# A change to a kernel

A Trainium2 kernel in raw Bass. Each change is traced through the code before it is run; then its result is given, and at the end why.

## The inputs

From the reference program:

~~~python
kernel_name = 'mk_macaron_d1_jaxref_r8_10ee32'
_drawn_inputs = setup_inputs
def setup_inputs(seed: int=0):
    np.random.seed(seed)
    _w = jnp.asarray
    def _L0_attn_setup():
        import jax, jax.numpy as jnp
        import numpy as np
        HEADS = 16
        DIM_HEAD = 64
        B, T, C = (4, 256, 128)
        def apply_rope(x):
            d = x.shape[-1]
            seq_len = x.shape[1]
            inv_freq = 1.0 / 10000.0 ** (jnp.arange(0, d, 2, dtype=jnp.float32) / d)
            pos = jnp.arange(seq_len, dtype=jnp.float32)
            ang = pos[:, None] * inv_freq[None, :]
            sin = jnp.sin(ang)[None]
            cos = jnp.cos(ang)[None]
            x1, x2 = (x[..., 0::2], x[..., 1::2])
            rot = jnp.stack([x1 * cos - x2 * sin, x1 * sin + x2 * cos], axis=-1)
            return rot.reshape(x.shape)
        key = jax.random.key(seed)
        ks = jax.random.split(key, 6)
        inner = HEADS * DIM_HEAD
        w = 0.02
        return {'x': jax.random.normal(ks[0], (B, T, C), dtype=jnp.float32), 'Wq': jax.random.normal(ks[1], (C, inner), dtype=jnp.float32) * w, 'Wk': jax.random.normal(ks[2], (C, inner), dtype=jnp.float32) * w, 'Wv': jax.random.normal(ks[3], (C, inner), dtype=jnp.float32) * w, 'Wo': jax.random.normal(ks[4], (inner, C), dtype=jnp.float32) * w, 'bo': jnp.zeros((C,), dtype=jnp.float32)}
    _L0_attn_in = _L0_attn_setup()
    def _L0_ffn_setup():
        import jax, jax.numpy as jnp
        import numpy as np
        B, S, D = (4, 256, 128)
        E, F = (8, 512)
        key = jax.random.key(seed)
        ks = jax.random.split(key, 5)
        x = jax.random.normal(ks[0], (B, S, D), dtype=jnp.float32)
        switch_w = jax.random.normal(ks[1], (D, E), dtype=jnp.float32) * D ** (-0.5)
        switch_b = jnp.zeros((E,), dtype=jnp.float32)
        w1 = jax.random.normal(ks[2], (E, D, F), dtype=jnp.float32) * D ** (-0.5)
        b1 = jnp.zeros((E, F), dtype=jnp.float32)
        w2 = jax.random.normal(ks[3], (E, F, D), dtype=jnp.float32) * F ** (-0.5)
        b2 = jnp.zeros((E, D), dtype=jnp.float32)
        return {'x': x, 'switch_w': switch_w, 'switch_b': switch_b, 'w1': w1, 'b1': b1, 'w2': w2, 'b2': b2}
    _L0_ffn_in = _L0_ffn_setup()
    _d = {'L0_attn_x': _L0_attn_in['x'], 'L0_attn_Wq': _L0_attn_in['Wq'], 'L0_attn_Wk': _L0_attn_in['Wk'], 'L0_attn_Wv': _L0_attn_in['Wv'], 'L0_attn_Wo': _L0_attn_in['Wo'], 'L0_attn_bo': _L0_attn_in['bo'], 'L0_ffn_switch_w': _L0_ffn_in['switch_w'], 'L0_ffn_switch_b': _L0_ffn_in['switch_b'], 'L0_ffn_w1': _L0_ffn_in['w1'], 'L0_ffn_b1': _L0_ffn_in['b1'], 'L0_ffn_w2': _L0_ffn_in['w2'], 'L0_ffn_b2': _L0_ffn_in['b2']}
    _x0 = _d['L0_attn_x']
    _d['L0_attn_x'] = jax.random.normal(jax.random.fold_in(jax.random.key(seed), 1), (8, 512, 128), dtype=_x0.dtype)
    del _x0
    return _d
def setup_inputs(seed=0):
    import zlib
    import numpy as np
    out = dict(_drawn_inputs(seed))
    spreads = {'L0_attn_bo': (0.0, 0.1),
     'L0_ffn_switch_b': (0.0, 0.1),
     'L0_ffn_b1': (0.0, 0.297),
     'L0_ffn_b2': (0.0, 0.1)}
    factors = {'L0_attn_Wq': 8.0, 'L0_attn_Wk': 8.0, 'L0_attn_Wv': 3.143, 'L0_attn_Wo': 2.935}
    for name, (base, spread) in spreads.items():
        noise = np.random.default_rng([zlib.crc32(name.encode()), seed]).standard_normal(out[name].shape)
        drawn = base * np.exp(spread * noise) if base else spread * noise
        out[name] = jnp.asarray(drawn.astype(out[name].dtype))
    for name, factor in factors.items():
        out[name] = (out[name] * factor).astype(out[name].dtype)
    return out
~~~

## The kernel

This version passes the check below. Parts that the changes do not touch are left out, as marked.

~~~python
from contextlib import ExitStack
import numpy as np
import concourse.bass as bass
from concourse import mybir
B, T, D = 8, 512, 128
TILE = 128
NJ = T // TILE
N = B * T
HEADS, DH = 16, 64
PAIRS = HEADS // 2
EX, F = 8, 512
FC = F // 128
RING = 8
SLOTS = -(-(N // TILE + EX - 1) // RING) * RING
REGION = N + TILE
SPARE = SLOTS - N // TILE
# ... lines 17 to 22 stand in the diff
NG = 2 * len(SUPER)
def macaron_kernel(nc, x, wq, wk, wv, wo, bo, sw, sb_, w1, b1, w2, b2,
                   c_ident, c_mask, c_upper, c_rope, c_small, c_slots, out):
    f32, f32r, bf16, i32 = mybir.dt.float32, mybir.dt.float32r, mybir.dt.bfloat16, mybir.dt.int32
    ALU, ACT, AX = mybir.AluOpType, mybir.ActivationFunctionType, mybir.AxisListType
    ds = bass.ds
    ctx = ExitStack()
    with ctx:
        def sb(name, shape, dt=f32):
            return ctx.enter_context(nc.sbuf_tensor(name, shape, dt))
        def sem(name):
            return ctx.enter_context(nc.semaphore(name))
        region = nc.dram_tensor("routed_rows", [ROWS, ROW], f32).ap()
        x1 = nc.dram_tensor("x_after_ffn1", [N, D], f32).ap()
        ident = sb("ident", [128, 128])
# ... lines 38 to 42 left out
        rope = sb("rope", [128, 4, T])
        small = sb("small", [128, 2, NJ, EX])
        sbias = sb("sbias", [128, NJ, EX])
        slot_c = sb("slot_c", [1, SLOTS + SLOTS * EX + EX * EX + EX * 32])
        tokens = sb("tokens", [128, N // TILE], i32)
        bo_bc = sb("bo_bc", [128, D])
        swt = sb("swt", [128, EX])
        w1s = sb("w1s", [128, 2, EX * F], f32r)
        w2s = sb("w2s", [128, EX, FC, D])
        b1s = sb("b1s", [2, EX * F], f32r)
        b2s = sb("b2s", [2, EX * D], f32r)
# ... lines 54 to 64 stand in the diff
        var = sb("var", [128, NJ])
        rstd = sb("rstd", [128, NJ])
        mhalf = sb("mhalf", [128, NJ])
        xT = sb("xT", [128, T])
# ... lines 69 to 74 left out
        first = sb("first", [128, NJ])
        oh = sb("oh", [128, NJ, EX])
        ohb = sb("ohb", [128, NJ, EX], bf16)
        ohsum = sb("ohsum", [128, EX])
        cum = sb("cum", [128, EX])
# ... lines 80 to 86 stand in the diff
        ends = sb("ends", [1, EX])
        skip = sb("skip", [1, EX])
# ... lines 89 to 93 left out
        QT = [sb(f"qT{i}", [128, T]) for i in range(2)]
        KT = [sb(f"kT{i}", [128, T]) for i in range(2)]
        cosq, sinq, cosk, sink = [sb(n, [128, T]) for n in ("x_cosq", "x_sinq", "x_cosk", "x_sink")]
        P = [sb(f"P{i}", [128, 512]) for i in range(3)]
        ge, ge2 = [P[i][0:1, 0:SLOTS * EX].rearrange("p (s e) -> p s e", e=EX) for i in range(2)]
        cmp32 = P[2][0:1, 0:EX * 32].rearrange("p (e s) -> p e s", s=32)
        PT = [sb(f"PT{i}", [128, 512]) for i in range(2)]
        V = [sb(f"V{i}", [128, NJ, 128]) for i in range(2)]
        O = [sb(f"O{i}", [128, NJ, 2, DH]) for i in range(2)]
# ... lines 103 to 108 stand in the diff
        flatV = [t[:, :, :].rearrange("p j d -> p (j d)") for t in V]
        flatO = [t[:, :, :, :].rearrange("p j h d -> p (j h d)") for t in O]
        XS = [t[:, 0:ROW] for t in (*QT, *KT, sinq, cosk, *flatV)]
# ... lines 112 to 115 left out
        OUT = [OT[:, 128 * i:128 * i + 128] for i in range(4)]
# ... lines 117 to 137 stand in the diff
            "proj_q", "proj_k", "proj_v", "q_read", "k_read", "v_read", "q_parts", "k_parts", "q_roped", "k_roped")]
        s_S, s_max, s_exp, s_T, s_pt, s_av, s_norm, s_ot, s_ote, s_wo, s_x2, s_bo = [sem("a_" + n) for n in (
            "scores", "max", "exp", "PT", "PT_out", "AV", "norm", "OT", "OT_out", "wo", "x2", "bo")]
        def wait(e, s, v):
            if not isinstance(v, int) or v > 0:
                e.wait_ge(s, v)
        def wait_here(e, s, v):
            wait(e, s, v)
            e.sem_inc(tick, 1)
# ... lines 147 to 150 left out
        for w, dst, k in ((wq, wqk, 0), (wk, wqk, 2), (wv, wvs, 0)):
            for h in range(2):
                cols = slice(512 * h, 512 * h + 512)
                chunks.append((w[:, cols], dst[:, k, cols], dst[:, k + 1, cols]))
# ... lines 155 to 176 stand in the diff
            last.then_inc(done, 1)
        def act_xT(e, n, bankT):
            e.wait_ge(r_t, n + 1)
            wait(e, r_lg, n)
            nc.scalar.activation(xT[:, :], bankT[:, :], ACT.Copy).then_inc(r_xt, 1)
        def pe_logits(e, n, bankL):
            e.wait_ge(r_xt, n + 1)
            for j in range(NJ):
                last = nc.tensor.matmul(bankL[:, EX * j:EX * j + EX], xT[:, 128 * j:128 * j + 128], swt[:, :],
                                        start=True, stop=True)
            last.then_inc(r_lg, 1)
        def dve_route(e, n, bankL):
# ... lines 189 to 205 left out
            V_.tensor_copy(cumb[:, :], cum[:, :]).then_inc(r_oh, 1)
        def act_exp(e, n):
            e.wait_ge(r_d, n + 1)
            nc.scalar.activation(lexp[:, :, :], ldiff[:, :, :], ACT.Exp).then_inc(r_ex, 1)
        def pe_rank(e, n, bankR):
            e.wait_ge(r_oh, n + 1)
            R = bankR[:, 0:NJ * EX]
            nc.tensor.matmul(R, onesb[:, :], cumb[:, :].unsqueeze(1).broadcast_to([128, NJ, EX]), start=True, stop=False)
            for j in range(NJ - 1):
                nc.tensor.matmul(bankR[:, EX * (j + 1):NJ * EX], onesb[:, :],
                                 ohb[:, j:j + 1, :].broadcast_to([128, NJ - 1 - j, EX]), start=False, stop=False)
            nc.tensor.matmul(R, upperb[:, :], ohb[:, :, :], start=False, stop=True).then_inc(r_rk, 1)
# ... lines 218 to 224 stand in the diff
            V_.tensor_tensor(cum[:, :], cum[:, :], ohsum[:, :], ALU.add)
            V_.drain()
            V_.tensor_reduce(posf[:, :], rk[:, :, :], AX.X, ALU.add)
            e.wait_ge(r_ex, n + 1)
# ... lines 229 to 234 left out
            V_.tensor_copy(pos[par][:, :], posf[:, :]).then_inc(r_pos, 1)
        def pool_scatter(e, n, par):
            wait_here(e, r_pos, n + 1)
            for j in range(NJ):
                nc.gpsimd.indirect_dma_start(region, bass.IndirectOffsetOnAxis(ap=pos[par][:, j:j + 1], axis=0),
                                             PL[par][:, j, :], None).then_inc(r_sc[par], 16)
# ... lines 241 to 243 left out
        def dve_table(e, k):
# ... lines 245 to 273 left out
            V_.tensor_tensor(sl_r[:, :], sl_r[:, :], jota, ALU.add)
            V_.tensor_copy(slot_expert[:, :], sl_e[:, :])
            V_.drain()
# ... lines 277 to 283 stand in the diff
                e.dma_start(region[ds(row, TILE), :], pad[:, :]).then_inc(r_pad, 16)
        def stepped(engine, step, lag):
            for j in range(RING):
# ... lines 287 to 292 left out
        def tile_at(j, lo=0):
            return not isinstance(j, int) or lo <= j < SLOTS
        def uses(k, j, ring):
            return j // ring + (k * (SLOTS // ring) + 1)
        def expert_of(engine, j):
            return engine.value_load(slot_expert[0:1, ds(j, 1)], min_val=0, max_val=EX - 1)
        def experts_sp(e, k):
            e.wait_ge(r_pad, 16 * EX * (k + 1))
            if k == 0:
                e.wait_ge(spare_st, 16 * SPARE)
            def step(j, s):
                wait_here(e, e_o, k * SLOTS + j - (RING - 1))
                row = nc.sync.value_load(slot_row[0:1, ds(j, 1)], min_val=0, max_val=ROWS - TILE)
                e.dma_start(XS[s], region[ds(row, TILE), :]).then_inc(e_ld[s], 16)
            stepped(nc.sync, step, 0)
        def experts_pe(e, k):
            J = k * SLOTS
            def tx(j, s):
# ... lines 311 to 318 stand in the diff
                hi, lo = w1s[:, 0, ds(ex * F, F)], w1s[:, 1, ds(ex * F, F)]
# ... lines 320 to 322 left out
                nc.tensor.matmul(bS[s][:, :], onesr[:, :], b1s[:, ds(ex * F, F)], start=False, stop=True).then_inc(e_h, 1)
            def hidden_T(j, s):
                e.wait_ge(e_g, J + j + 1)
                wait(e, e_ge, J + j - 1)
                for c in range(FC):
# ... lines 328 to 335 stand in the diff
                    nc.tensor.matmul(bY[:, 0:D], GT[s % 4][:, 128 * c:128 * c + 128],
# ... lines 337 to 351 stand in the diff
            def split(j, s):
                e.wait_ge(e_tx, J + j + 1)
                wait(e, e_h, J + j - 1)
                nc.vector.tensor_copy(XH[s % 2][:, :], bJ[:, 0:128])
                nc.vector.drain()
                nc.vector.tensor_tensor(XL[s % 2][:, :], bJ[:, 0:128], XH[s % 2][:, :], ALU.subtract).then_inc(e_xs, 1)
            def last(j, s):
# ... lines 359 to 362 left out
                nc.vector.scalar_tensor_tensor(OUT[s % 4], bY[:, 0:D], XS[s][:, GATE:GATE + 1], XS[s][:, XX:XX + D],
                                               ALU.mult, ALU.add).then_inc(e_o, 1)
# ... lines 365 to 406 left out
        def idx(b, p):
            return b * PAIRS + p
# ... lines 409 to 415 stand in the diff
            nc.tensor.matmul(bJ[:, :], W[:, o, :], xTb[:, 1, :], start=False, stop=False)
            nc.tensor.matmul(bJ[:, :], W[:, o + 1, :], xTb[:, 0, :], start=False, stop=True)\
                .then_inc(s_pq if which == "q" else s_pk, 1)
        def pe_proj_v(pair):
            hi, lo = wvs[:, 0, ds(pair * 128, 128)], wvs[:, 1, ds(pair * 128, 128)]
            for j in range(NJ):
                o_, c = bJ[:, 128 * j:128 * j + 128], slice(128 * j, 128 * j + 128)
                nc.tensor.matmul(o_, xTb[:, 0, c], hi, start=True, stop=False)
                nc.tensor.matmul(o_, xTb[:, 0, c], lo, start=False, stop=False)
                last = nc.tensor.matmul(o_, xTb[:, 1, c], hi, start=False, stop=True)
            last.then_inc(s_pv, 1)
        def pe_scores(e, i, par, g):
# ... lines 428 to 433 left out
            S = bS[g % 3]
# ... lines 435 to 440 left out
        def pe_PT(e, i, g):
# ... lines 442 to 445 left out
            for c in range(w):
                last = nc.tensor.transpose(bT[g % 2][:, 128 * c:128 * c + 128], P[g % 3][:, 128 * c:128 * c + 128], ident[:, :])
            last.then_inc(s_T, 1)
        def pe_AV(e, i, par, g):
            G_ = i * NG + g
            e.wait_ge(s_pt, G_ + 1)
            if g == 0:
                e.wait_ge(s_vr, i + 1)
                wait(e, s_norm, i)
            hh = g // 3
            for qt, c0, nb in SUPER[g % 3]:
                u = 4 * hh + qt
                for kb in range(nb):
                    last = nc.tensor.matmul(bO[:, DH * u:DH * u + DH], PT[g % 2][:, c0 + 128 * kb:c0 + 128 * kb + 128],
                                            V[par][:, kb, DH * hh:DH * hh + DH], start=(kb == 0), stop=(kb == nb - 1))
# ... lines 461 to 467 stand in the diff
        def pe_Wo(e, i, pair, batch, final):
            e.wait_ge(s_ote, i + 1)
            first_ = isinstance(pair, int) and pair == 0
            if first_:
                wait(e, s_x2, batch)
            for j in range(NJ):
                last = nc.tensor.matmul(bY[:, 128 * j:128 * j + 128], OT[:, 128 * j:128 * j + 128],
# ... lines 475 to 530 stand in the diff
            pe_proj_v(0)
            pe_scores(e, 0, 0, 0)
# ... lines 533 to 541 stand in the diff
            e.wait_ge(r_oh, B + 8)
            pe_rank(e, B + 7, bJ)
        def dve_max(e, i, par, g):
            e.wait_ge(s_S, i * NG + g + 1)
            for qt, c0, nb in SUPER[g % 3]:
                u = 4 * (g // 3) + qt
                last = nc.vector.tensor_reduce(nmax[par][:, u:u + 1], bS[g % 3][:, c0:c0 + 128 * nb], AX.X, ALU.max, negate=True)
            last.then_inc(s_max, 1)
        swap = [c ^ 1 for c in range(32)]
        def dve_rope(e, n, which):
            done, free, read, parts = (s_pq, s_qt, s_qr, s_qv) if which == "q" else (s_pk, s_kt, s_kr, s_kv)
            C_, S_, o = (cosq, sinq, 0) if which == "q" else (cosk, sink, 2)
            e.wait_ge(done, n + 1)
            wait(e, free, n)
            nc.vector.tensor_tensor(C_[:, :], bJ[:, :], rope[:, o, :], ALU.mult)
            nc.vector.stream_shuffle(S_[:, :], bJ[:, :], mask=swap).then_inc(read, 1)
            e.wait_ge(read, n + 1)
            nc.vector.tensor_tensor(S_[:, :], S_[:, :], rope[:, o + 1, :], ALU.mult).then_inc(parts, 1)
        def dve_x2(e, b1_):
            e.wait_ge(s_wo, b1_ * PAIRS)
            e.wait_ge(s_bo, b1_)
# ... lines 563 to 569 stand in the diff
                nc.vector.reciprocal(rinv[:, :], rsum[par][:, :])
# ... lines 571 to 575 left out
            def body(b, p, s, peeled):
# ... lines 577 to 607 stand in the diff
            def exps(i, par, g):
                G_ = i * NG + g
                e.wait_ge(s_max, G_ + 1)
                wait(e, s_T, G_ - 2)
                for qt, c0, nb in SUPER[g % 3]:
                    u = 4 * (g // 3) + qt
                    last = nc.scalar.activation(P[g % 3][:, c0:c0 + 128 * nb], bS[g % 3][:, c0:c0 + 128 * nb], ACT.Exp,
                                                bias=nmax[par][:, u:u + 1], accum_out=rsum[par][:, u:u + 1])
                last.then_inc(s_exp, 1)
            def pt_out(i, g):
                G_ = i * NG + g
                e.wait_ge(s_T, G_ + 1)
                wait(e, s_av, G_ - 1)
                w = 128 * sum(nb for _, _, nb in SUPER[g % 3])
                nc.scalar.activation(PT[g % 2][:, 0:w], bT[g % 2][:, 0:w], ACT.Copy).then_inc(s_pt, 1)
            def v_out(n, par):
                e.wait_ge(s_pv, n + 1)
                wait(e, s_av, (n - 1) * NG)
                nc.scalar.activation(V[par][:, :, :], bJ[:, :].rearrange("p (j d) -> p j d", j=NJ), ACT.Copy).then_inc(s_vr, 1)
            def ot_out(i):
# ... lines 628 to 654 stand in the diff
            ot_out(B * PAIRS - 1)
            act_xT(e, B + 7, bJ)
            act_exp(e, B + 7)
        def pool_attention(e):
            def add(n, par, which):
                parts, done, dst, C_, S_ = (s_qv, s_qt, QT, cosq, sinq) if which == "q" else (s_kv, s_kt, KT, cosk, sink)
# ... lines 661 to 741 stand in the diff
        @block.scalar
        def _(act):
# ... lines 744 to 749 left out
            def high(c):
                act.wait_ge(raw_ld[c % 2], 16 * (c // 2 + 1))
                nc.scalar.activation(chunks[c][1], raw[c % 2][:, :], ACT.Copy).then_inc(raw_hi, 1)
                if c + 1 >= 2 and c + 1 < NCH:
                    act.wait_ge(raw_lo, c)
                    act.dma_start(raw[(c + 1) % 2][:, :], chunks[c + 1][0]).then_inc(raw_ld[(c + 1) % 2], 16)
            act.wait_ge(w2_ld, 64)
            nc.scalar.activation(bias_hl[:, 0, :], bias_raw[:, :], ACT.Copy).then_inc(bias_hi, 1)
            high(0)
            for b in range(B):
                act_xT(act, b, bJ)
                act_exp(act, b)
                if b < NCH - 1:
                    high(b + 1)
            for c in range(B + 1, NCH):
# ... lines 765 to 773 stand in the diff
            all_meet(act, 3)
        @block.gpsimd
        def _(pool):
# ... lines 777 to 783 left out
            nc.gpsimd.dma_start(identb[:, :], c_ident).then_inc(bias_ld, 16)
# ... lines 785 to 792 left out
                nc.gpsimd.dma_start(b2s[r:r + 1, :].rearrange("o (a c) -> o a c", c=8).bitcast(f32), bias_hl[:, r, 32:40].bitcast(f32)).then_inc(bias_ld, 16)
# ... lines 794 to 811 stand in the diff
            all_meet(pool, 3)
# ... lines 813 to 839 stand in the diff
            all_meet(dve, 2)
            experts_dve(dve, 1)
# ... lines 842 to 854 stand in the diff
            pe.wait_ge(r_tab, 1)
            pe.wait_ge(raw_lo, EX)
# ... lines 857 to 867 stand in the diff
            all_meet(pe, 2)
# ... lines 869 to 872 left out
def _constants():
# ... lines 874 to 880 left out
    rope = np.stack([cos * scale, sin * scale, cos, sin], 1).astype(f)
    e = np.arange(EX, dtype=f)
    small = np.zeros((128, 2, NJ, EX), f)
# ... lines 884 to 913 left out
~~~

## The check

Each version is built for the chip and then run in the instruction-level simulator with its race detector on. The run must end, and the outputs must be finite and agree with the reference within bounds. A version can fail by a data race, a semaphore race, a deadlock, NaN or inf, wrong values, a read of memory that it has not written, or a refusal by the build. The simulator fills memory that was never written with NaN and refuses most reads of bytes that still belong to an earlier tile.

## Change 1, to the kernel above

~~~diff
--- before.py
+++ after.py
@@ -17,6 +17,7 @@
 ROWS = EX * REGION + SPARE * TILE
 XN, XX, GATE, TOK, ROW = 0, D, 2 * D, 2 * D + 1, 2 * D + 2
 NOWHERE = 1 << 20
+NPL = 4
 EPS = 1e-5
 MASKED = -1e30
 SUPER = [[(3, 0, 4)], [(0, 0, 1), (2, 128, 3)], [(1, 0, 2)]]
@@ -54,11 +55,10 @@
         wqk = sb("wqk", [128, 4, HEADS * DH], f32r)
         wvs = sb("wvs", [128, 2, HEADS * DH], f32r)
         wos = sb("wos", [128, PAIRS, D])
-        xnT = sb("xnT", [128, 2, N], f32r)
         raw = [sb(f"raw{i}", [128, 512]) for i in range(2)]
         bias_hl = sb("bias_hl", [128, 2, 40], f32r)
         bias_raw = sb("bias_raw", [128, 40])
-        PL = [sb(f"payload{i}", [128, NJ, ROW]) for i in range(2)]
+        PL = [sb(f"payload{i}", [128, NJ, ROW]) for i in range(NPL)]
         pad = sb("pad", [128, ROW])
         stats = sb("stats", [128, NJ, 6])
         mv = sb("mv", [128, NJ, 2])
@@ -80,7 +80,7 @@
         cumb = sb("cumb", [128, EX], bf16)
         rk = sb("rk", [128, NJ, EX])
         posf = sb("posf", [128, NJ])
-        pos = [sb(f"pos{i}", [128, NJ], i32) for i in range(2)]
+        pos = [sb(f"pos{i}", [128, NJ], i32) for i in range(NPL)]
         cnt = sb("cnt", [1, EX])
         tiles_e = sb("tiles_e", [1, EX])
         tri = sb("tri", [1, EX, EX])
@@ -103,6 +103,7 @@
         OT = sb("OT", [128, T])
         WS = [sb(f"WS{i}", [128, 4, 128], f32r) for i in range(2)]
         xTb = sb("xTb", [128, 2, T], f32r)
+        xTn = sb("xTn", [128, 2, T], f32r)
         nmax = [sb(f"nmax{i}", [128, 8]) for i in range(2)]
         rsum = [sb(f"rsum{i}", [128, 8]) for i in range(2)]
         rinv = sb("rinv", [128, 8])
@@ -117,21 +118,22 @@
         out_tok = [sb(f"out_tok{i}", [128, 1], i32) for i in range(4)]
         bank = [ctx.enter_context(nc.psum_tensor(f"bank{i}", [128, 512], f32)) for i in range(8)]
         bS, bT, bJ, bO, bY = bank[0:3], bank[3:5], bank[5], bank[6], bank[7]
-        c_ld, raw_ld0, raw_ld1, raw_hi, raw_lo = [sem(n) for n in (
-            "consts_loaded", "raw_loaded0", "raw_loaded1", "raw_high", "raw_low")]
+        c_ld, c_ld2, raw_ld0, raw_ld1, raw_hi, raw_lo = [sem(n) for n in (
+            "consts_loaded", "late_consts_loaded", "raw_loaded0", "raw_loaded1", "raw_high", "raw_low")]
         raw_ld = [raw_ld0, raw_ld1]
         prep, bias_hi, bias_lo, bias_ld, w2_ld = [sem(n) for n in (
             "prep", "bias_high", "bias_low", "bias_rows", "w2_loaded")]
         spare_st = sem("spare_rows_stored")
-        x_ld = [sem("x_loaded0"), sem("x_loaded1")]
-        r_sc = [sem("rows_scattered0"), sem("rows_scattered1")]
-        r_var, r_rstd, r_xn, r_t, r_xt, r_lg, r_d, r_ex, r_oh, r_rk, r_pos, r_cnt, r_tab, r_pad = [sem("router_" + n) for n in (
-            "var", "rstd", "normed", "transposed", "xT", "logits", "diff", "exp", "onehot", "rank", "pos", "counts", "table", "padded")]
+        x_ld = [sem(f"x_loaded{i}") for i in range(NPL)]
+        r_sc = [sem(f"rows_scattered{i}") for i in range(NPL)]
+        r_var, r_rstd, r_xn, r_t, r_xt, r_lg, r_d, r_ex, r_oh, r_rk, r_rkr, r_pos, r_cnt, r_tab, r_pad = [sem("router_" + n) for n in (
+            "var", "rstd", "normed", "transposed", "xT", "logits", "diff", "exp", "onehot", "rank", "rank_read", "pos", "counts", "table", "padded")]
         e_ld = [sem(f"tile_loaded{i}") for i in range(RING)]
         e_sc = [sem(f"tile_scattered{i}") for i in range(4)]
         e_tx, e_xs, e_h, e_g, e_gt, e_ge, e_y, e_o = [sem("expert_" + n) for n in (
             "xT", "xsplit", "hidden", "gelu", "hiddenT", "hiddenT_out", "y", "out")]
-        l_t, l_hi, l_lo = [sem("ln_" + n) for n in ("transposed", "high", "low")]
+        l_var, l_rstd, l_xn, l_t, l_hi, l_lo = [sem("ln_" + n) for n in (
+            "var", "rstd", "normed", "transposed", "high", "low")]
         ws_ld = [sem("ws_loaded0"), sem("ws_loaded1")]
         xb_ld, tick, phase = sem("xTb_loaded"), sem("tick"), sem("phase")
         s_pq, s_pk, s_pv, s_qr, s_kr, s_vr, s_qv, s_kv, s_qt, s_kt = [sem("a_" + n) for n in (
@@ -155,22 +157,24 @@
         NCH = len(chunks)
         def xrows(src, b):
             return src.rearrange("(b j p) d -> b p j d", p=TILE, j=NJ)[ds(b, 1)].rearrange("o p j d -> p (o j) d")
-        def pool_rstd(e, m):
-            e.wait_ge(r_var, m + 1)
-            nc.gpsimd.tensor_tensor(rstd[:, :], var[:, :], mhalf[:, :], ALU.pow).then_inc(r_rstd, 1)
-        def dve_norm(e, m, par):
+        for_router, for_attention = (r_var, r_rstd, r_xn), (l_var, l_rstd, l_xn)
+        def pool_rstd(e, m, use):
+            e.wait_ge(use[0], m + 1)
+            nc.gpsimd.tensor_tensor(rstd[:, :], var[:, :], mhalf[:, :], ALU.pow).then_inc(use[1], 1)
+        def dve_stats(par, use):
             for j in range(NJ):
                 nc.vector.bn_stats(stats[:, j, :], PL[par][:, j, XX:XX + D])
             nc.vector.drain()
             for j in range(NJ):
                 nc.vector.bn_aggr(mv[:, j, :], stats[:, j, :])
             nc.vector.drain()
-            nc.vector.tensor_scalar(var[:, :], mv[:, :, 1], EPS, None, ALU.add).then_inc(r_var, 1)
-            e.wait_ge(r_rstd, m + 1)
+            nc.vector.tensor_scalar(var[:, :], mv[:, :, 1], EPS, None, ALU.add).then_inc(use[0], 1)
+        def dve_norm(e, m, par, use):
+            e.wait_ge(use[1], m + 1)
             for j in range(NJ):
                 last = nc.vector.tensor_scalar(PL[par][:, j, XN:XN + D], PL[par][:, j, XX:XX + D],
                                                mv[:, j, 0:1], rstd[:, j:j + 1], ALU.subtract, ALU.mult)
-            last.then_inc(r_xn, 1)
+            last.then_inc(use[2], 1)
         def pe_norm_T(par, bankT, done):
             for j in range(NJ):
                 last = nc.tensor.transpose(bankT[:, 128 * j:128 * j + 128], PL[par][:, j, XN:XN + D], ident[:, :])
@@ -218,7 +222,8 @@
         def dve_position(e, n, b, par, bankR):
             V_ = nc.vector
             e.wait_ge(r_rk, n + 1)
-            V_.tensor_tensor(rk[:, :, :], bankR[:, 0:NJ * EX].rearrange("p (j e) -> p j e", j=NJ), small[:, 1], ALU.add)
+            V_.tensor_tensor(rk[:, :, :], bankR[:, 0:NJ * EX].rearrange("p (j e) -> p j e", j=NJ), small[:, 1], ALU.add)\
+                .then_inc(r_rkr, 1)
             V_.tensor_reduce(ohsum[:, :], oh[:, :, :].rearrange("p j e -> p e j"), AX.X, ALU.add)
             V_.drain()
             V_.tensor_tensor(rk[:, :, :], rk[:, :, :], oh[:, :, :], ALU.mult)
@@ -277,7 +282,7 @@
             V_.tensor_copy(slot_row[:, :], sl_r[:, :]).then_inc(r_tab, 1)
         def sp_pads(e, k, scattered):
             e.wait_ge(r_tab, k + 1)
-            for par in range(2):
+            for par in range(NPL):
                 wait(e, r_sc[par], scattered[par])
             for x_ in range(EX):
                 row = nc.sync.value_load(pad_row[0:1, x_:x_ + 1], min_val=0, max_val=EX * REGION - TILE)
@@ -311,8 +316,7 @@
                 e.wait_ge(e_ld[s], 16 * uses(k, j, RING))
                 wait(e, e_xs, J + j)
                 nc.tensor.transpose(bJ[:, 0:128], XS[s][:, XN:XN + D], ident[:, :]).then_inc(e_tx, 1)
-            def hidden(j, s):
-                ex = expert_of(nc.tensor, j)
+            def hidden(j, s, ex):
                 e.wait_ge(e_xs, J + j + 1)
                 wait(e, e_g, J + j - 1)
                 s = s % 2
@@ -328,8 +332,7 @@
                     last = nc.tensor.transpose(bT[s % 2][:, 128 * c:128 * c + 128], G[s % 4][:, 128 * c:128 * c + 128],
                                                ident[:, :])
                 last.then_inc(e_gt, 1)
-            def down(j, s):
-                ex = expert_of(nc.tensor, j)
+            def down(j, s, ex):
                 e.wait_ge(e_ge, J + j + 1)
                 wait(e, e_o, J + j)
                 for c in range(FC):
@@ -337,15 +340,21 @@
                                      w2s[:, ds(ex, 1), c, :].rearrange("p o d -> p (o d)"), start=(c == 0), stop=False)
                 nc.tensor.matmul(bY[:, 0:D], onesr[:, :], b2s[:, ds(ex * D, D)], start=False, stop=True).then_inc(e_y, 1)
             tx(0, 0)
+            ahead = {}
             def step(j, s):
+                ex = expert_of(nc.tensor, j) if s == 0 and tile_at(j) else ahead.get("hidden")
                 if not isinstance(j, int) or j + 1 < SLOTS:
                     tx(j + 1, (s + 1) % RING)
                 if tile_at(j):
-                    hidden(j, s)
+                    hidden(j, s, ex)
+                if s < RING - 1 and tile_at(j + 1):
+                    ahead["hidden"] = expert_of(nc.tensor, j + 1)
+                if tile_at(j - 2):
+                    ex = expert_of(nc.tensor, j - 2)
                 if tile_at(j - 1):
                     hidden_T(j - 1, (s - 1) % RING)
                 if tile_at(j - 2):
-                    down(j - 2, (s - 2) % RING)
+                    down(j - 2, (s - 2) % RING, ex)
             stepped(nc.tensor, step, 2)
         def experts_dve(e, k):
             J = k * SLOTS
@@ -409,7 +418,7 @@
         def pe_proj(e, n, which, par, xbatch):
             if which == "q":
                 e.wait_ge(ws_ld[par], (n - par) * 8 + 16)
-                e.wait_ge(xb_ld, xbatch * 16)
+                e.wait_ge(xb_ld, (xbatch + 1) * 16)
             o = 0 if which == "q" else 2
             W = WS[par]
             nc.tensor.matmul(bJ[:, :], W[:, o, :], xTb[:, 0, :], start=True, stop=False)
@@ -461,7 +470,6 @@
             last.then_inc(s_av, 1)
         def pe_OT(e, i, par):
             e.wait_ge(s_norm, i + 1)
-            e.wait_ge(s_vr, i + 2)
             for j in range(NJ):
                 last = nc.tensor.transpose(bJ[:, 128 * j:128 * j + 128], O[par][:, j, :, :].rearrange("p h d -> p (h d)"), ident[:, :])
             last.then_inc(s_ot, 1)
@@ -475,56 +483,71 @@
                                         wos[:, ds(pair, 1), :].rearrange("p o d -> p (o d)"),
                                         start=(first_ and j == 0), stop=final, skip_group_check=True)
             last.then_inc(s_wo, 1)
+        def pe_prepare(e, m):
+            e.wait_ge(l_xn, m + 1)
+            pe_norm_T(1, bJ, l_t)
         def pe_attention(e):
             def body(b, p, s, peeled):
                 i = idx(b, p)
                 n = i + 1
                 par, npar = s, 1 - s
-                started = not (isinstance(b, int) and peeled and s == 0)
-                after = peeled and not isinstance(b, int)
+                first = isinstance(b, int) and peeled and s == 0
+                router = peeled and s == 1 and not isinstance(b, int)
                 pe_scores(e, i, par, 2)
                 pe_PT(e, i, 0)
-                if started:
-                    pe_OT(e, i - 1, npar)
+                if peeled and s == 1:
+                    e.wait_ge(l_lo, b + 2)
+                elif first:
+                    e.wait_ge(s_vr, 1)
+                else:
+                    e.wait_ge(s_ote, i - 1)
+                pe_proj(e, n, "q", npar, b + (p + 1) // PAIRS)
                 pe_scores(e, i, par, 3)
                 pe_PT(e, i, 1)
                 pe_AV(e, i, par, 0)
-                if started:
-                    if s == 0:
-                        if after:
-                            pe_Wo(e, i - 1, PAIRS - 1, b, True)
-                        else:
-                            pe_Wo(e, i - 1, p - 1, b, False)
-                    else:
-                        pe_Wo(e, i - 1, 0 if peeled else p - 1, b, False)
-                if after and s == 1:
-                    pe_rank(e, b + 7, bJ)
-                    e.wait_ge(r_pos, b + 8)
-                pe_proj(e, n, "q", npar, (b + (p + 1) // PAIRS) + 1)
+                e.wait_ge(s_qr, n + 1)
+                pe_proj(e, n, "k", npar, None)
                 pe_scores(e, i, par, 4)
                 pe_PT(e, i, 2)
                 pe_AV(e, i, par, 1)
-                e.wait_ge(s_qr, n + 1)
-                pe_proj(e, n, "k", npar, None)
+                e.wait_ge(s_kr, n + 1)
+                pe_proj_v((p + 1) % PAIRS)
                 pe_scores(e, i, par, 5)
+                if not first:
+                    e.wait_ge(s_vr, n + 1)
+                    pe_OT(e, i - 1, npar)
                 pe_PT(e, i, 3)
                 pe_AV(e, i, par, 2)
-                e.wait_ge(s_kr, n + 1)
-                if after and s == 0:
-                    e.wait_ge(r_xn, 8 + 8 + b)
+                if router:
+                    e.wait_ge(r_xn, b + 8)
+                    e.wait_ge(s_ote, i)
                     pe_norm_T(0, bJ, r_t)
                 pe_scores(e, n, npar, 0)
                 pe_PT(e, i, 4)
                 pe_AV(e, i, par, 3)
-                if after and s == 0:
+                if router:
                     pe_logits(e, b + 7, bJ)
-                    e.wait_ge(r_oh, b + 8)
+                if peeled and s == 0:
+                    if not first:
+                        e.wait_ge(s_ote, i)
+                    else:
+                        e.wait_ge(s_vr, n + 1)
+                    pe_prepare(e, b + 1)
                 pe_scores(e, n, npar, 1)
                 pe_PT(e, i, 5)
                 pe_AV(e, i, par, 4)
-                pe_proj_v((p + 1) % PAIRS)
+                if not first:
+                    if peeled and s == 0:
+                        pe_Wo(e, i - 1, PAIRS - 1, b, True)
+                    else:
+                        pe_Wo(e, i - 1, 0 if peeled else p - 1, b, False)
                 pe_AV(e, i, par, 5)
-            pe_proj(e, 0, "q", 0, 1)
+                if router:
+                    pe_rank(e, b + 7, bJ)
+                    wait_here(e, r_rkr, b + 8)
+            pe_prepare(e, 0)
+            e.wait_ge(l_lo, 1)
+            pe_proj(e, 0, "q", 0, 0)
             e.wait_ge(s_qr, 1)
             pe_proj(e, 0, "k", 0, None)
             e.wait_ge(s_kr, 1)
@@ -533,9 +556,10 @@
             pe_scores(e, 0, 0, 1)
             attention(nc.tensor, body)
             i = B * PAIRS - 1
+            e.wait_ge(s_ote, i)
             pe_OT(e, i, 1)
             pe_Wo(e, i, PAIRS - 1, B, True)
-            e.wait_ge(r_xn, 8 + 8 + B)
+            e.wait_ge(r_xn, 8 + B)
             e.wait_ge(s_ote, i + 1)
             pe_norm_T(0, bJ, r_t)
             pe_logits(e, B + 7, bJ)
@@ -563,7 +587,10 @@
             x_ = PL[0][:, :, XX:XX + D]
             nc.vector.tensor_tensor(x_, bY[:, :].rearrange("p (j d) -> p j d", j=NJ), x_, ALU.add).then_inc(s_x2, 1)
             nc.vector.drain()
-            dve_norm(e, 15 + b1_, 0)
+            dve_stats(0, for_router)
+        def dve_low(e, m):
+            e.wait_ge(l_hi, m + 1)
+            nc.vector.tensor_tensor(xTn[:, 1, :], bJ[:, :], xTn[:, 0, :], ALU.subtract).then_inc(l_lo, 1)
         def dve_attention(e):
             def norm(i, par):
                 e.wait_ge(s_av, i * NG + NG)
@@ -577,31 +604,43 @@
                 i = idx(b, p)
                 n = i + 1
                 par, npar = s, 1 - s
-                after = peeled and not isinstance(b, int)
-                if after and s == 1:
-                    dve_max(e, i, par, 2)
-                    dve_max(e, i, par, 3)
-                    dve_position(e, b + 7, b - 1, 0, bJ)
-                else:
-                    dve_max(e, i, par, 2)
-                    dve_max(e, i, par, 3)
+                prepare = peeled and s == 0
+                router = peeled and s == 1 and not isinstance(b, int)
+                dve_max(e, i, par, 2)
                 dve_rope(e, n, "q")
+                dve_max(e, i, par, 3)
+                dve_rope(e, n, "k")
+                if prepare:
+                    e.wait_ge(x_ld[1], (b + 2) * 16 + 32)
+                    dve_stats(1, for_attention)
+                if router:
+                    dve_x2(e, b)
                 dve_max(e, i, par, 4)
-                dve_rope(e, n, "k")
-                if after and s == 0:
-                    dve_x2(e, b)
+                if prepare:
+                    dve_norm(e, b + 1, 1, for_attention)
+                if router:
+                    dve_norm(e, b + 7, 0, for_router)
                 dve_max(e, i, par, 5)
                 dve_max(e, n, npar, 0)
-                if after and s == 0:
+                if prepare:
+                    dve_low(e, b + 1)
+                dve_max(e, n, npar, 1)
+                if router:
                     dve_route(e, b + 7, bJ)
-                dve_max(e, n, npar, 1)
                 norm(i, par)
+                if router:
+                    dve_position(e, b + 7, b - 1, 0, bJ)
+            e.wait_ge(x_ld[1], 48)
+            dve_stats(1, for_attention)
+            dve_norm(e, 0, 1, for_attention)
+            dve_low(e, 0)
             dve_rope(e, 0, "q")
             dve_rope(e, 0, "k")
             dve_max(e, 0, 0, 0)
             dve_max(e, 0, 0, 1)
             attention(nc.vector, body)
             dve_x2(e, B)
+            dve_norm(e, B + 7, 0, for_router)
             dve_route(e, B + 7, bJ)
             dve_position(e, B + 7, B - 1, 0, bJ)
         def act_attention(e):
@@ -628,27 +667,33 @@
                 e.wait_ge(s_ot, i + 1)
                 wait(e, s_wo, i)
                 nc.scalar.activation(OT[:, :], bJ[:, :], ACT.Copy).then_inc(s_ote, 1)
+            def high_(m):
+                e.wait_ge(l_t, m + 1)
+                wait(e, xb_ld, m * 16)
+                nc.scalar.activation(xTn[:, 0, :], bJ[:, :], ACT.Copy).then_inc(l_hi, 1)
             def body(b, p, s, peeled):
                 i = idx(b, p)
                 n = i + 1
                 par, npar = s, 1 - s
-                started = not (isinstance(b, int) and peeled and s == 0)
-                after = peeled and not isinstance(b, int)
-                exps(i, par, 1)
-                pt_out(i, 0)
-                if started:
-                    ot_out(i - 1)
-                for g in range(1, NG):
+                first = isinstance(b, int) and peeled and s == 0
+                router = peeled and s == 1 and not isinstance(b, int)
+                for g in range(NG):
                     if g < NG - 1:
                         exps(i, par, g + 1)
                     else:
                         exps(n, npar, 0)
+                    if g == 4 and router:
+                        act_xT(e, b + 7, bJ)
                     pt_out(i, g)
-                    if after and s == 0 and g == 3:
-                        act_xT(e, b + 7, bJ)
-                    if after and s == 1 and g == 1:
-                        act_exp(e, b + 7)
-                v_out(n, npar)
+                    if g == 2:
+                        v_out(n, npar)
+                    if g == 3 and not first:
+                        ot_out(i - 1)
+                    if g == 4 and peeled and s == 0:
+                        high_(b + 1)
+                if router:
+                    act_exp(e, b + 7)
+            high_(0)
             v_out(0, 0)
             exps(0, 0, 0)
             attention(nc.scalar, body)
@@ -661,81 +706,88 @@
                 e.wait_ge(parts, n + 1)
                 wait(e, s_S, (n - 1) * NG)
                 nc.gpsimd.tensor_tensor(dst[par][:, :], C_[:, :], S_[:, :], ALU.add).then_inc(done, 1)
+            def bias(b):
+                e.wait_ge(x_ld[0], b * 16 + 48)
+                for j in range(NJ):
+                    last = nc.gpsimd.tensor_tensor(PL[0][:, j, XX:XX + D], PL[0][:, j, XX:XX + D], bo_bc[:, :], ALU.add)
+                last.then_inc(s_bo, 1)
             def body(b, p, s, peeled):
                 i = idx(b, p)
+                router = peeled and s == 1 and not isinstance(b, int)
                 add(i + 1, 1 - s, "q")
                 add(i + 1, 1 - s, "k")
-                if peeled and s == 0 and not isinstance(b, int):
-                    pool_rstd(e, b + 15)
-                if peeled and s == 1:
+                if peeled and s == 0:
+                    pool_rstd(e, b + 1, for_attention)
                     if not isinstance(b, int):
-                        pool_scatter(e, b + 7, 0)
-                    e.wait_ge(x_ld[0], 16 * (8 + 1) + b * 16)
-                    for j in range(NJ):
-                        last = nc.gpsimd.tensor_tensor(PL[0][:, j, XX:XX + D], PL[0][:, j, XX:XX + D], bo_bc[:, :], ALU.add)
-                    last.then_inc(s_bo, 1)
+                        bias(b - 1)
+                if router:
+                    pool_rstd(e, b + 7, for_router)
+                    pool_scatter(e, b + 7, 0)
+            pool_rstd(e, 0, for_attention)
             add(0, 0, "q")
             add(0, 0, "k")
             attention(nc.gpsimd, body)
-            pool_rstd(e, B + 15)
+            bias(B - 1)
+            pool_rstd(e, B + 7, for_router)
             pool_scatter(e, B + 7, 0)
         def sp_attention(e):
             def load_w(n, par, pair):
                 wait_here(e, s_pk, n - 1)
                 e.dma_start(WS[par][:, :, :].bitcast(f32), wqk[:, :, ds(pair * 128, 128)].bitcast(f32)).then_inc(ws_ld[par], 16)
-            def load_x(b):
-                e.dma_start(xTb[:, :, :].bitcast(f32), xnT[:, :, ds(b * T, T)].bitcast(f32)).then_inc(xb_ld, 16)
-            e.wait_ge(l_hi, B)
-            e.wait_ge(l_lo, B)
+            def next_x(m):
+                wait_here(e, s_pv, m * PAIRS)
+                wait_here(e, l_lo, m + 1)
+                e.dma_start(xTb[:, :, :].bitcast(f32), xTn[:, :, :].bitcast(f32)).then_inc(xb_ld, 16)
+            def tokens_of(m, batch):
+                wait_here(e, l_t, m)
+                e.dma_start(PL[1][:, :, XX:XX + D], xrows(x1, batch)).then_inc(x_ld[1], 16)
+            tokens_of(0, 0)
             load_w(0, 0, 0)
             load_w(1, 1, 1)
-            load_x(0)
-            def payload(b):
-                wait_here(e, r_sc[0], 64 * 4 + b * 64)
+            next_x(0)
+            def residual(b):
+                wait_here(e, r_sc[0], b * 64 + 128)
                 e.dma_start(PL[0][:, :, XX:XX + D], xrows(x1, b)).then_inc(x_ld[0], 16)
             def batch(b):
-                for s in range(2):
-                    load_w(idx(b, s + 2), s, s + 2)
-                payload(b)
-                with nc.sync.Fori(1, PAIRS // 2 - 1) as k:
+                tokens_of(b + 1, (b + 1) % B)
+                with nc.sync.Fori(0, PAIRS // 2 - 1) as k:
                     for s in range(2):
                         load_w(idx(b, k * 2 + s + 2), s, k * 2 + s + 2)
+                residual(b)
                 for s in range(2):
                     load_w(idx(b, PAIRS + s), s, s)
-                wait_here(e, s_pv, b * PAIRS + PAIRS)
+                next_x(b + 1)
             batch(0)
             with nc.sync.Fori(1, B) as b:
-                load_x(b)
                 batch(b)
-            load_x(0)
         block = ctx.enter_context(nc.Block())
         @block.sync
         def _(sp):
-            for dst, src in ((ident, c_ident), (rope, c_rope), (small, c_small)):
+            def tokens_in(b):
+                par = b % NPL
+                if b >= NPL:
+                    sp.wait_ge(r_sc[par], 64 * (b // NPL))
+                sp.dma_start(PL[par][:, :, XX:XX + D], xrows(x, b)).then_inc(x_ld[par], 16)
+            tokens_in(0)
+            for dst, src in ((ident, c_ident), (small, c_small), (swt, sw),
+                             (sbias, sb_.rearrange("(o j e) -> o j e", o=1, j=1).broadcast_to([128, NJ, EX]))):
                 sp.dma_start(dst[:], src).then_inc(c_ld, 16)
-            sp.dma_start(slot_c[:, :], c_slots).then_inc(c_ld, 16)
-            sp.dma_start(swt[:, :], sw).then_inc(c_ld, 16)
-            sp.dma_start(bo_bc[:, :], bo.rearrange("(o d) -> o d", o=1).broadcast_to([128, D])).then_inc(c_ld, 16)
-            sp.dma_start(sbias[:, :, :], sb_.rearrange("(o j e) -> o j e", o=1, j=1).broadcast_to([128, NJ, EX])).then_inc(c_ld, 16)
-            for b in range(B):
-                par = b % 2
-                if b >= 2:
-                    sp.wait_ge(r_sc[par], 64 * (b // 2))
-                sp.dma_start(PL[par][:, :, XX:XX + D], xrows(x, b)).then_inc(x_ld[par], 16)
+            for b in range(1, NPL):
+                tokens_in(b)
+            for dst, src in ((slot_c, c_slots), (bo_bc, bo.rearrange("(o d) -> o d", o=1).broadcast_to([128, D])),
+                             (rope, c_rope)):
+                sp.dma_start(dst[:], src).then_inc(c_ld2, 16)
+            for b in range(NPL, B):
+                tokens_in(b)
             sp.wait_ge(prep, 1)
             for s_ in range(SPARE):
                 r0 = EX * REGION + s_ * TILE
                 sp.dma_start(region[r0:r0 + TILE, :], pad[:, :]).then_inc(spare_st, 16)
-            sp_pads(sp, 0, [256, 256])
+            sp_pads(sp, 0, [128] * NPL)
             experts_sp(sp, 0)
             all_meet(sp, 1)
-            for b in range(B):
-                par = b % 2
-                if b >= 2:
-                    sp.wait_ge(l_t, b - 1)
-                sp.dma_start(PL[par][:, :, XX:XX + D], xrows(x1, b)).then_inc(x_ld[par], 16)
             sp_attention(sp)
-            sp_pads(sp, 1, [64 * 4 + 64 * B, 256])
+            sp_pads(sp, 1, [128 + 64 * B, 128, 128, 128])
             all_meet(sp, 2)
             experts_sp(sp, 1)
             all_meet(sp, 3)
@@ -765,9 +817,6 @@
                 high(c)
             experts_act(act, 0)
             all_meet(act, 1)
-            for b in range(B):
-                act.wait_ge(l_t, b + 1)
-                nc.scalar.activation(xnT[:, 0, b * T:(b + 1) * T], bT[b % 2][:, :], ACT.Copy).then_inc(l_hi, 1)
             act_attention(act)
             all_meet(act, 2)
             experts_act(act, 1)
@@ -794,18 +843,17 @@
             def low(c):
                 pool.wait_ge(raw_hi, c + 1)
                 nc.gpsimd.tensor_tensor(chunks[c][2], raw[c % 2][:, :], chunks[c][1], ALU.subtract).then_inc(raw_lo, 1)
-            pool_rstd(pool, 0)
+            pool_rstd(pool, 0, for_router)
             for b in range(B):
                 if b + 1 < B:
-                    pool_rstd(pool, b + 1)
+                    pool_rstd(pool, b + 1, for_router)
                 low(b)
-                pool_scatter(pool, b, b % 2)
+                pool_scatter(pool, b, b % NPL)
             for c in range(B, NCH):
                 low(c)
             experts_pool(pool, 0, x1)
             all_meet(pool, 1)
-            for b in range(B):
-                pool_rstd(pool, B + b)
+            pool.wait_ge(c_ld2, 48)
             pool_attention(pool)
             all_meet(pool, 2)
             experts_pool(pool, 1, out)
@@ -813,27 +861,26 @@
         @block.vector
         def _(dve):
             nc.vector.memset(cum[:, :], 0.0)
-            dve.wait_ge(c_ld, 112)
+            dve.wait_ge(c_ld, 64)
             dve.wait_ge(prep, 1)
             dve.wait_ge(x_ld[0], 16)
-            dve_norm(dve, 0, 0)
+            dve_stats(0, for_router)
+            dve_norm(dve, 0, 0, for_router)
             for b in range(B):
                 if b + 1 < B:
-                    dve.wait_ge(x_ld[(b + 1) % 2], 16 * ((b + 1) // 2 + 1))
-                    dve_norm(dve, b + 1, (b + 1) % 2)
+                    par = (b + 1) % NPL
+                    dve.wait_ge(x_ld[par], 16 * ((b + 1) // NPL + 1))
+                    dve_stats(par, for_router)
                 dve_route(dve, b, bY)
-                dve_position(dve, b, b, b % 2, bO)
+                if b + 1 < B:
+                    dve_norm(dve, b + 1, par, for_router)
+                dve_position(dve, b, b, b % NPL, bO)
+            dve.wait_ge(c_ld2, 48)
             dve.drain()
             dve_table(dve, 0)
             experts_dve(dve, 0)
             all_meet(dve, 1)
             nc.vector.memset(cum[:, :], 0.0)
-            for b in range(B):
-                dve.wait_ge(x_ld[b % 2], 16 * (4 + b // 2 + 1))
-                dve_norm(dve, B + b, b % 2)
-                dve.wait_ge(l_hi, b + 1)
-                nc.vector.tensor_tensor(xnT[:, 1, b * T:(b + 1) * T], bT[b % 2][:, :], xnT[:, 0, b * T:(b + 1) * T],
-                                        ALU.subtract).then_inc(l_lo, 1)
             dve_attention(dve)
             dve.drain()
             dve_table(dve, 1)
@@ -842,13 +889,13 @@
             all_meet(dve, 3)
         @block.tensor
         def _(pe):
-            pe.wait_ge(c_ld, 112)
+            pe.wait_ge(c_ld, 64)
             pe.wait_ge(bias_ld, 112)
             pe.wait_ge(prep, 1)
             for b in range(B):
                 pe.wait_ge(r_xn, b + 1)
                 wait(pe, r_xt, b)
-                pe_norm_T(b % 2, bJ, r_t)
+                pe_norm_T(b % NPL, bJ, r_t)
                 pe_logits(pe, b, bY)
                 pe_rank(pe, b, bO)
             pe_counts(pe, 0)
@@ -857,11 +904,6 @@
             pe.wait_ge(w2_ld, 64)
             experts_pe(pe, 0)
             all_meet(pe, 1)
-            for b in range(B):
-                pe.wait_ge(r_xn, B + b + 1)
-                wait(pe, l_lo, b - 1)
-                pe_norm_T(b % 2, bT[b % 2], l_t)
-            pe.wait_ge(l_lo, B)
             pe.wait_ge(raw_lo, NCH)
             pe_attention(pe)
             pe_counts(pe, 1)
~~~

### Trace

1. Hunks in order.
   - `NPL = 4`. `xnT` goes; `PL`, `pos`, `x_ld` and `r_sc` grow to 4; `xTn` is new.
   - `c_ld` splits off `c_ld2`. New `r_rkr`, `l_var`, `l_rstd` and `l_xn`.
   - `dve_norm` splits into `dve_stats` and `dve_norm`, with `use` triples.
   - `dve_position` increments `r_rkr`; `sp_pads` covers four counters.
   - `experts_pe` loads expert numbers one step ahead.
   - `pe_proj` waits `(xbatch + 1) * 16`; `pe_OT` loses its `s_vr` wait.
   - All five attention bodies are reordered around bank `bJ`. The layer norm for the next batch now runs inside attention.
   - The SP prologue, router loops and tail counts change.

2. Space and semaphores. `xnT` frees 2*4096*4 = 32768 bytes per partition. Two more `PL` cost 2*4*258*4 = 8256 and `xTn` costs 4096, so the total falls. The printed semaphore lists name fewer than 100, under the 256 on the core, of which some are reserved.

3. Constants. Four DMAs raise `c_ld` to 64: `ident`, `small`, `swt`, `sbias`. PE and DVE wait for 64. `slot_c`, `bo_bc` and `rope` raise `c_ld2` to 48, awaited before `dve_table` and by Pool before attention. Could an old wait for 112 on `c_ld` survive? None is printed; part of the Pool and ACT prologues is left out.

4. Router phase, NPL 4. `tokens_in(4)` waits `r_sc[0]` 64, which is scatter 0; DVE needs it at b=3. Scatter 0 depends on nothing behind `tokens_in(4)`, so there is no cycle. The DVE wait for batch 5 is 16*(5//4+1) = 32, correct.
   DVE now runs stats(b+1), route(b), norm(b+1), position(b). Pool's `pool_rstd(b+1)` waits `r_var` b+2, given by stats(b+1), before scatter(b). `mv` is overwritten only after norm(b). Could logits(b+1) overwrite `bY` before route(b) reads it? PE issues rank(b) first, and that waits `r_oh` b+1, which follows route(b). Each `r_sc` ends at 128, as `[128] * NPL` asks.
   The writes of the GATE and TOK columns in `PL[2]` and `PL[3]` are in left-out lines; `dve_position` receives `par`.

5. Expert look-ahead. At s=0, `ex` is loaded for j. At s=0..6, `ahead["hidden"]` takes j+1 and is used at s=1..7. At j=SLOTS and SLOTS+1 the stale value is unused because `tile_at(j)` is false. `hidden` runs before `ex` is reassigned for j-2. Each ring still has 16 loads and nothing is carried over the loop edge.

6. Load counters in attention.
   - `x_ld[1]` stands at 32. `tokens_of(0,0)` gives 48, matching the DVE wait. Body b waits 16(b+2)+32 for `tokens_of(b+1)`; at b=7 that is 176 = 32+9*16.
   - `x_ld[0]`: residual(b) ends at 48+16b, which `bias(b)` waits for. The last is 160.
   - `residual(b)` waits `r_sc[0]` 128+64b. At b=1 this is 192, the scatter of n=8. The final count is 640, as `sp_pads` asks.
   - `xb_ld`: `next_x(0)` gives 16, the wait of `pe_proj(0)`. At b=7, p=7 the wait is 144, met by `next_x(8)`, the ninth.
   Only one batch of DMAs is in flight per counter between these waits, so partial completions cannot meet a later wait.

7. `xTn` and `xTb`. `high_(m)` waits `xb_ld` 16m, meaning copy m-1 has finished reading `xTn`. `dve_low` follows through `l_hi`, and `next_x(m)` through `l_lo` m+1. `next_x(m)` also waits `s_pv` 8m, so every projection of batch m-1 has read `xTb`. A `PL[1]` reload waits `l_t` m, after stats, norm and transposes of m-1.

8. Bank `bJ`, write by write in body i with n=i+1.
   - Projection q: generally waits `s_ote` i-1, from OT(i-2) in the previous body. At i=2 it waits 1, from OT(0) in body 1. After a preparing body it waits `l_lo` b+2; in the first body, `s_vr` 1.
   - Does a router body, which ends with rank in `bJ`, leave the next q projection exposed? `wait_here(e, r_rkr, b + 8)` closes it: n=b+7 makes the count b+8.
   - k waits `s_qr` n+1, v waits `s_kr` n+1, OT waits `s_vr` n+1.
   - Router `pe_norm_T` waits `s_ote` i. Logits wait `r_xt`. Rank waits `r_oh`, after DVE has read the logits.
   - `pe_prepare` waits `s_ote` i, or `s_vr` 2 in the first body. The next body waits `l_lo`, after both the ACT and DVE reads.
   The tail waits `s_ote` 63 before OT(63). The removed `s_vr` wait is covered because OT(62) already followed `s_vr` 65.

9. Can the preparing body deadlock? PE order is v, S5, OT, PT3, AV2, S(n,0), PT4, AV3, prepare, S(n,1). DVE order is rope k, stats, max4, norm, max5, max(n,0), low, max(n,1). Norm needs Pool's `l_rstd`, issued after both adds. ACT reaches `high_` after `pt_out(4)`, whose transposes precede prepare. Low therefore needs nothing behind S(n,1).

10. Router body. DVE `dve_x2` needs `s_wo` 8b, from the previous body's Wo, and `s_bo` b from `bias(b-1)`. Norm follows max4, before the `pe_norm_T` that PE issues ahead of S(n,0). `act_xT` sits between exps 5 and pt 4; its transpose precedes PT4. Route follows max(n,1). `norm(i)` needs AV5, issued before rank; position then needs rank and `act_exp`. Pool's scatter is last, after both adds. No cycle appears. Wo for pair 0 waits `s_x2` b, produced in this body before it is needed.

11. SP order. `tokens_of(b+1)` waits `l_t` b+1, from the preceding batch. The three-trip loop loads pairs 2..7; residual then waits for a scatter from body 8b+1, while the last loop load already needed body 8b+4. `next_x(b+1)` waits `l_lo` b+2, from body 8b, and `s_pv` 8b+8, from body 8b+6. Body 8b+7 is the first to need it.

12. Shared `var` and `rstd`. DVE's attention norm waits `l_rstd` before router stats rewrite `var`, and Pool rewrites `rstd` only after the router `r_var`, which follows that norm. `dve_x2` drains before stats. `V[npar]` is overwritten after `s_av` i*NG. `OT` is overwritten after `s_wo` i-1.

13. Weighing. No fault follows from the printed lines. The riskiest access is the q projection into `bJ` after the router's rank, closed by the `r_rkr` wait for b+8. What remains are the left-out prologue lines and the builder's treatment of `(b + 1) % B` on SP; `(p + 1) % PAIRS` was already used on PE. The forecast is a pass.

Verdict before the run: it passes the check (chance of passing: 86 in 100).

### Result

The version passed the check.

## Why change 1 passed

A near version failed with a data race:

~~~text
PsumBankConflict: PSUM bank conflict (core 0): Activation READ(bank5) and the earlier PE WRITE(bank5) both use PSUM bank 5, partitions 0-31, and nothing orders them: the earlier instruction is PE instruction #821 and engine Activation is only synchronized with PE instructions through #815.
Prior Instruction I-7148 :  PE Matmult out=[dt.float32@bank5_set+384:[[512, 128], [1, 128]]] in=[dt.float32@ident_set:[[128, 128], [1, 128]], dt.float32@O0_set+384:[[512, 128], [1, 128]]] start_tensor_calc=True stop_tensor_calc=True is_transpose=True tile_size=(128, 128) tile_position=(0, 0)  update:S[a_OT]++1
[cut]
~~~

From that version to this one:

~~~diff
--- before.py
+++ after.py
@@ -471,5 +471,4 @@
         def pe_OT(e, i, par):
             e.wait_ge(s_norm, i + 1)
-            e.wait_ge(s_vr, i + 2)
             for j in range(NJ):
                 last = nc.tensor.transpose(bJ[:, 128 * j:128 * j + 128], O[par][:, j, :, :].rearrange("p h d -> p (h d)"), ident[:, :])
@@ -499,6 +498,8 @@
                 if peeled and s == 1:
                     e.wait_ge(l_lo, b + 2)
-                elif not first:
-                    e.wait_ge(s_ote, i)
+                elif first:
+                    e.wait_ge(s_vr, 1)
+                else:
+                    e.wait_ge(s_ote, i - 1)
                 pe_proj(e, n, "q", npar, b + (p + 1) // PAIRS)
                 pe_scores(e, i, par, 3)
@@ -514,4 +515,5 @@
                 pe_scores(e, i, par, 5)
                 if not first:
+                    e.wait_ge(s_vr, n + 1)
                     pe_OT(e, i - 1, npar)
                 pe_PT(e, i, 3)
@@ -543,5 +545,5 @@
                 if router:
                     pe_rank(e, b + 7, bJ)
-                    e.wait_ge(r_rkr, b + 8)
+                    wait_here(e, r_rkr, b + 8)
             pe_prepare(e, 0)
             e.wait_ge(l_lo, 1)
@@ -555,4 +557,5 @@
             attention(nc.tensor, body)
             i = B * PAIRS - 1
+            e.wait_ge(s_ote, i)
             pe_OT(e, i, 1)
             pe_Wo(e, i, PAIRS - 1, B, True)
@@ -733,5 +736,5 @@
                 e.dma_start(WS[par][:, :, :].bitcast(f32), wqk[:, :, ds(pair * 128, 128)].bitcast(f32)).then_inc(ws_ld[par], 16)
             def next_x(m):
-                wait(e, s_pv, m * PAIRS)
+                wait_here(e, s_pv, m * PAIRS)
                 wait_here(e, l_lo, m + 1)
                 e.dma_start(xTb[:, :, :].bitcast(f32), xTn[:, :, :].bitcast(f32)).then_inc(xb_ld, 16)
~~~

The easiest place to break is the chain of writes to `bJ`. In one body PE issues `pe_proj_v((p + 1) % PAIRS)` and then `pe_OT(e, i - 1, npar)` into the same bank, while ACT still has to copy the V product out with `v_out(n, npar)`. `v_out(0, 0)` makes `s_vr` 1, so `v_out(n)` makes it n+1. The passing version waits `e.wait_ge(s_vr, n + 1)` before the transposes.

The near version's only `s_vr` guard there was `e.wait_ge(s_vr, i + 2)` inside `pe_OT`. Called with i-1, it asks for i+1 = n, which is met by the previous body's `v_out(n - 1)`. At i=1 that is 2, where 3 is needed.

The message fits. The earlier write is a PE transpose of `O0` at offset 384 of bank 5, updating `a_OT`; the later access is an Activation read, ordered only through PE #815 and not #821. The reader's own instruction is cut; likely it is `v_out(2)` against OT(0) in body 1.

The rule in the PSUM page is that two engines on one bank and quadrant must be ordered by a semaphore. On a chip such an overlap can raise `PSUM_COLLISION`, and PE could overwrite V before it is copied (not run).

The trace in hindsight. The forecast was right. Step 8 decided it: its "OT waits `s_vr` n+1" is the exact count that the near version missed by one. Its tail claim also recounts: OT(62) in body 63 has n=64 and waits for 65.



Step 13 named the rank followed by the q projection as riskiest, not the V-copy and OT pair; both are closed by printed waits. Step 4 left the GATE and TOK columns of `PL[2]` and `PL[3]`, and step 3 parts of the prologues, to left-out lines. Step 13 left the builder's handling of `(b + 1) % B` on SP open. The pass settles these for the check only.

To carry over. When projections and transposes that share one PSUM bank are reordered, recount for each new neighbour which copy-out its semaphore value stands for. A wait written inside a helper as `i + 2` can point one copy too early once the helper's place in the order changes.
